# A change to a kernel

A Trainium2 kernel in raw Bass. Each change is traced through the code before it is run; then its result is given, and at the end why.

## The inputs

From the reference program:

~~~python
kernel_name = 'mk_prb_d1_jaxref_r8_3d9be5'
~~~

The reference program's inputs, by name, type and shape:

~~~text
L0_attn_x: float32 [16, 256, 128]
L0_attn_Wq: float32 [8, 8]
L0_attn_Wk: float32 [8, 8]
L0_attn_Wv: float32 [8, 8]
L0_ffn_gate_w: float32 [128, 16]
L0_ffn_gate_b: float32 [16]
L0_ffn_w1: float32 [16, 128, 176]
L0_ffn_b1: float32 [16, 176]
L0_ffn_w3: float32 [16, 128, 176]
L0_ffn_b3: float32 [16, 176]
L0_ffn_w2: float32 [16, 176, 128]
L0_ffn_b2: float32 [16, 128]
L0_ffn_sw1: float32 [128, 352]
L0_ffn_sb1: float32 [352]
L0_ffn_sw3: float32 [128, 352]
L0_ffn_sb3: float32 [352]
L0_ffn_sw2: float32 [352, 128]
L0_ffn_sb2: float32 [128]
~~~

## The kernel

This version passes the check below. Parts that the changes do not touch are left out, as marked.

~~~python
import concourse.bass as bass
from concourse import mybir
from contextlib import ExitStack
ALU = mybir.AluOpType
ACT = mybir.ActivationFunctionType
AX = mybir.AxisListType
F32 = mybir.dt.float32
F32R = mybir.dt.float32r
BF16 = mybir.dt.bfloat16
I32 = mybir.dt.int32
U32 = mybir.dt.uint32
P = 128
C, T = 16, 256
N = C * T
NT = N // P
GT = 4
NG = NT // GT
GW = GT * P
QT = 2 * GT
POOLED = (4, 5)
HT = NT // 2
H, D = 16, 8
NE, F = 16, 176
FH = F // 2
FP = 96
SP3 = 112
F2 = 2 * F
SF = 352
# ... lines 29 to 35 stand in the diff
UP_BANK = (0, 2)
X_BANK, AT_BANK, DN_BANK = (2, 5), (7, 4), 6
ROW = P + 16
TOK, CWT = P + 1, P + 2
RS = N // P + 1
ND = NS - 2 * N // P
NSL = NE * RS + ND
NZ = NE + ND
CL, NC = 2, NT // 2
YX = 8
DONE = (HT, HT + 8, HT + 12, HT + 14, NT)
LV = len(DONE) + 1
TAIL = tuple((c, 2) for c in range(0, C - 2, 2)) + ((C - 2, 1), (C - 1, 1))
# ... lines 49 to 69 stand in the diff
WQ = NE * F2 // NW
NBIAS = NE * F2
K_ID, K_BLK, K_U, K_ONE = 0, 128, 256, 384
K_REV = 512
K_SLOT = K_REV + NE
K_EOFF = K_SLOT + 1
# ... lines 76 to 83 stand in the diff
K_SB = K_GB + NE
K_HL = K_SB + 2 * NB
K_FIN = K_HL + NE
K_FINB = K_FIN + UN
KW = K_FINB + UN
WARM = 9
NY = 2 * N + NZ * P
class Chain:
    def __init__(self, eng, sem):
        self.eng, self.sem, self.base, self.n = eng, sem, 0, 0
    def did(self, ins):
        ins.then_inc(self.sem, 1)
        self.n += 1
    def sync(self, ins=None):
        if ins is not None:
            self.did(ins)
        self.eng.wait_ge(self.sem, self.base + self.n)
# ... lines 101 to 104 left out
def build(nc, d):
    ctx = ExitStack()
    with ctx:
        def sb(name, shape, dt=F32):
            return ctx.enter_context(nc.sbuf_tensor(name, shape, dt))
        def sem(name):
            return ctx.enter_context(nc.semaphore(name))
        xslot = nc.dram_tensor("xslot", (NSL * P, ROW), F32).ap()
# ... lines 113 to 118 stand in the diff
        X = sb("X", [P, NT, P])
        XR = sb("XR", [P, NT, ROW])
        xnT = sb("xnT", [P, N])
# ... lines 122 to 127 left out
        fzb = sb("fzb", [P, NZ * ROW])
        fz = fzb[:]
        xsum = sb("xsum", [P, C])
# ... lines 131 to 135 left out
        gw, gb = kc[:, K_GW:K_GW + NE], kc[0:1, K_GB:K_GB + NE]
        sbc = kc[:, K_SB:K_SB + 2 * NB].rearrange("p (c k) -> p c k", k=2)
        fw = sb("fw", [P, NE * (F2 + 2 * P)])
# ... lines 139 to 144 stand in the diff
        w13l = sb("w13l", [P, NE * F2], F32R)
        rxh = sb("rxh", [P, 4, P], F32R)
        rxl = sb("rxl", [P, 4, P], F32R)
# ... lines 148 to 153 stand in the diff
        gate = sb("gate", [P, 8, NT * NE])
        lg, ex, lg2, m1, m2, eq = (gate[:, k].rearrange("p (t e) -> p t e", e=NE) for k in range(6))
        keep = gate[:, 7, 0:NE * HT].rearrange("p (e t) -> p e t", t=HT)
        Vb = gate[:, 0:4].rearrange("p k w -> p (k w)").rearrange("p (c e) -> p c e", c=C)
        sm = sb("sm", [P, 8, NT])
        se = gate[:, 6, 0:3 * LV * NE].rearrange("p (k w) -> p k w", k=3)
        mxa = sb("mxa", [P, 2 * H])
# ... lines 161 to 167 left out
        fin = sb("fin", [1, len(FINAL) * UN], I32)
        finf = sb("finf", [1, len(FINAL) * UN])
        sS = sb("sS", [P, 2, NB, GW])
        sG = w13l[:].bitcast(F32)[:, 0:2 * NB * GW].rearrange("p (b c w) -> p b c w", b=2, c=NB)
        vS = sb("vS", [C, P])
        def landing(c, w):
            flat, n = (XR[:].rearrange("p t r -> p (t r)"), c) if c < YX else (xnT, c - YX)
            return flat[:, n * 2 * CL * P:(n + w) * 2 * CL * P].rearrange("p (t k e) -> p t k e", k=2, e=P)
# ... lines 176 to 186 stand in the diff
        rev_b = kc[:, K_REV:K_REV + NE].rearrange("p (a e) -> p a e", a=1).to_broadcast([P, HT, NE])
# ... lines 188 to 194 stand in the diff
        s_var, s_std, s_rs, s_xn, s_xp, s_tp, s_xt = (sem(n) for n in ("s_var", "s_std", "s_rs", "s_xn", "s_xp", "s_tp", "s_xt"))
        s_gl, s_y, s_pr, s_m2 = (sem(n) for n in ("s_gl", "s_y", "s_pr", "s_m2"))
        s_lg, s_dl, s_ds, s_exg, s_exa, s_v, s_vs = (sem(n) for n in ("s_lg", "s_dl", "s_ds", "s_exg", "s_exa", "s_v", "s_vs"))
        s_cum, s_tot, s_rk, s_em, s_idx, s_cw, s_pad, s_sl, s_slt = (
            sem(n) for n in ("s_cum", "s_tot", "s_rk", "s_em", "s_idx", "s_cw", "s_pad", "s_sl", "s_slt"))
        s_up, s_sg, s_si, s_sm, s_z, s_za = (sem(n) for n in ("s_up", "s_sg", "s_si", "s_sm", "s_z", "s_za"))
        s_at, s_ax = sem("s_at"), sem("s_ax")
        k_s1, k_r1 = (sem(n) for n in ("k_s1", "k_r1"))
        d_sc = [[[sem(f"d_sc{k}{h}{q}") for q in range(2)] for h in range(2)] for k in range(2)]
        d_rx = [sem(f"d_rx{u}") for u in range(UN)]
        d_y = [sem(f"d_y{u}") for u in range(UN)]
        r_tp, r_xh, r_xl, r_up, r_sg, r_a, r_at, r_att, r_dn, r_y = (
            sem(n) for n in ("r_tp", "r_xh", "r_xl", "r_up", "r_sg", "r_a", "r_at", "r_att", "r_dn", "r_y"))
        d_yl = [sem(f"d_yl{i}") for i in range(len(TAIL))]
        d_o = sem("d_o")
# ... lines 210 to 216 stand in the diff
        y_v = ydram[0:2 * N, :].rearrange("(p t k) e -> p t k e", t=NT, k=2)
        xs_v = xslot.rearrange("(s p) r -> s p r", p=P)
        def steps(run, between={}):
# ... lines 220 to 231 left out
        block = ctx.enter_context(nc.Block(no_gpsimd_drain=True))
        @block.sync
        def _(sp):
# ... lines 235 to 242 stand in the diff
            for g in range(4, NG):
                load_x(g)
            sp.dma_start(wbd[:].rearrange("p a b -> p (a b)"), d["wqk"]).then_inc(l_ws, 16)
# ... lines 246 to 255 stand in the diff
                sp.dma_start(bdram[k].rearrange("(p w) -> p w", p=P), part[:].bitcast(F32)).then_inc(d_bst, 16)
            sp.wait_ge(s_vs, 1)
            sp.dma_start(vdram.rearrange("a (c e) -> (a c) e", c=C), vS[:]).then_inc(d_vs, 16)
            pad = sp.alloc_register("pad")
            sp.wait_ge(s_pad, 1)
            for e in range(NE):
                sp.reg_load(pad, padr[0:1, e:e + 1])
                row = sp.snap(pad, min_val=e * RS * P, max_val=e * RS * P + N)
# ... lines 264 to 267 left out
            sp.dma_start(Vb.rearrange("p c e -> p (c e)"), vdram.to_broadcast([P, C * P])).then_inc(d_vb, 16)
            sp.wait_ge(d_bst, 32)
            sp.wait_ge(d_fill, 16 + 16 * NE)
            sp.dma_start(w13h[WP:P, :].bitcast(F32), bdram[0:1, :]).then_inc(d_bup, 16)
            sp.wait_ge(s_sm, 2 * NB)
            sp.dma_start(w13l[WP:P, :].bitcast(F32), bdram[1:2, :]).then_inc(d_bup, 16)
# ... lines 274 to 277 left out
            held = [sp.alloc_register(f"slot{v}") for v in range(HELD)]
            def load(j, u, used):
                at = slice(j, j + 1) if isinstance(j, int) else bass.ds(j, 1)
                sp.reg_load(held[u % HELD], emi[1:2, at])
                if used is not None:
# ... lines 283 to 289 stand in the diff
                load(u, u, None)
            sp.wait_ge(s_fin, 1)
            last = {}
            for n, i in enumerate(FINAL):
                last[i] = {}
                for j in range(NS - UN, COVER[FINAL[i] - 1]):
                    k = n * UN + j - (NS - UN)
                    last[i][j] = sp.value_load(fin[0:1, k:k + 1], min_val=16 * (j // UN), max_val=16 * (j // UN + 1))
            scattered(1)
            def fetch(i):
                c, w = TAIL[i]
                sp.dma_start(landing(c, w), y_v[:, c * CL:(c + w) * CL, :, :]).then_inc(d_yl[i], 16)
# ... lines 302 to 312 stand in the diff
            def store_added(i):
                c, w = TAIL[i]
                sp.wait_ge(s_l2, 2 * LOOP_ADDS.index(i) + 2)
                sp.dma_start(out_v[:, c:c + w, :],
                             X[:, c * CL:(c + w) * CL, :].rearrange("p (c b) e -> p c (b e)", b=CL)).then_inc(d_o, 16)
            landed(6)
            fetch(6)
            landed(7)
            fetch(7)
            landed(8)
            fetch(8)
            for i in LOOP_ADDS:
                store_added(i)
            for i in (7, 8):
                c, w = TAIL[i]
                sp.wait_ge(s_f2, TAIL_DVE.index(i) + 1)
                sp.dma_start(out_v[:, c:c + w, :],
                             X[:, c * CL:(c + w) * CL, :].rearrange("p (c b) e -> p c (b e)", b=CL)).then_inc(d_o, 16)
            for j in range(NS - UN, NS):
                sp.wait_ge(d_y[j % UN], 16 * (j // UN + 1))
            sp.wait_ge(d_o, 16 * len(TAIL))
        @block.gpsimd
        def _(pool):
# ... lines 336 to 338 left out
            ch.sync(pool.memset(keep, 1.0))
            pool.memset(keep[:, :, 0:1], 0.0).then_inc(k_keep, 1)
# ... lines 341 to 346 stand in the diff
            pool.tensor_copy(obf[:], kc[:, K_ONE:K_ONE + P]).then_inc(k_bf, 1)
            pool.wait_ge(k_fz, 1)
            pool.tensor_copy(fz.rearrange("p (s r) -> p s r", r=ROW)[:, :, TOK:TOK + 1].bitcast(I32),
                             kc[:, K_PAD:K_PAD + NZ].bitcast(I32).rearrange("p (s a) -> p s a", a=1)).then_inc(k_fz, 1)
            ch.did(pool.tensor_copy(XR[:, :, TOK:TOK + 1].bitcast(I32),
                                    kc[:, K_TOK:K_TOK + NT].bitcast(I32).rearrange("p (s a) -> p s a", a=1)))
            ch.did(pool.tensor_copy(alt[:, :, 0:1].bitcast(I32),
                                    kc[:, K_TOK2:K_TOK2 + NT].bitcast(I32).rearrange("p (s a) -> p s a", a=1)))
            pool.wait_ge(l_ws, 16)
            pool.tensor_tensor(wbd[:], wbd[:], kc[:, K_BLK:K_BLK + P].rearrange("p (a b) -> p a b", a=1)
                               .to_broadcast([P, 3, P]), ALU.mult).then_inc(k_wbd, 1)
            for g in POOLED:
                pool.wait_ge(s_rs, g // 2 + 1)
                for t in range(g * GT, (g + 1) * GT):
# ... lines 361 to 366 stand in the diff
                for k in range(2):
                    pool.wait_ge(s_idx, 2 * h + k + 1)
                    pool.wait_ge(s_cw, 2 * h + k + 1)
                    for q in range(2):
                        part = slice(h * HT + q * QT, h * HT + (q + 1) * QT)
# ... lines 372 to 374 left out
                        for t in range(part.start, part.stop):
                            if n in PACE_UP:
# ... lines 377 to 384 stand in the diff
                                                    XR[:, t, :], None).then_inc(d_sc[k][h][q], 16)
                            n += 1
            for p in range(NP):
                pool.wait_ge(r_y, p + 1)
                for j in range(2 * p, 2 * p + width(p)):
                    v = j % UN
                    gate()
                    pool.indirect_dma_start(ydram, bass.IndirectOffsetOnAxis(ap=RX[:, v, TOK:TOK + 1].bitcast(I32), axis=0),
                                            yb[:, v, :], None).then_inc(d_y[v], 16)
        @block.vector
        def _(dve):
            ch = Chain(dve, cd)
            def stats(g):
                dve.wait_ge(l_x[g], 16)
                for t in range(g * GT, (g + 1) * GT):
                    ins = dve.bn_stats(st[:, t, :], X[:, t, :])
                ch.sync(ins)
                for t in range(g * GT, (g + 1) * GT):
                    ins = dve.bn_aggr(mv[:, t, :], st[:, t, :])
                ins.then_inc(s_var, 1)
# ... lines 405 to 408 left out
            def norm(g):
                dve.wait_ge(s_rs, g // 2 + 1)
                for t in range(g * GT, (g + 1) * GT):
                    ins = dve.tensor_scalar(XR[:, t, 0:P], X[:, t, :], mv[:, t, 0:1], rstd[:, t:t + 1],
                                            ALU.subtract, ALU.mult)
                ins.then_inc(s_xn, 1)
            def half(h):
                return slice(h * HT, (h + 1) * HT)
            def flat(v, h):
                return v[:, half(h)].rearrange("p t e -> p (t e)")
            def first(h):
                v = half(h)
                at = PS[:, G_BANK[h], 0:HT * NE].rearrange("p (t e) -> p t e", e=NE)
                dve.wait_ge(s_gl, (h + 1) * NG // 2)
                ch.sync(dve.tensor_reduce(sm[:, MX, v], at, AX.X, ALU.max))
                dve.tensor_tensor(lg[:, v], at, over_e(sm[:, MX, v]), ALU.subtract).then_inc(s_dl, 1)
# ... lines 425 to 431 left out
            def second(h):
                v = half(h)
                dve.tensor_reduce(sm[:, MX2, v], lg2[:, v], AX.X, ALU.max).then_inc(s_m2, 1)
# ... lines 435 to 443 left out
            def weigh(h):
# ... lines 445 to 449 left out
                dve.tensor_tensor(alt[:, v, 1:2], sm[:, CW2, v].rearrange("p (t a) -> p t a", a=1),
                                  XR[:, v, CWT:CWT + 1], ALU.mult).then_inc(s_cw, 1)
            def rank(h):
                dve.wait_ge(k_keep, 1)
                dve.tensor_tensor_scan(cum[:, h].rearrange("p e t -> p (e t)"), keep.rearrange("p e t -> p (e t)"),
                                       mbf[:, h].rearrange("p e t -> p (e t)"), 0.0, ALU.mult, ALU.add).then_inc(s_cum, 1)
            def index(k, h):
# ... lines 457 to 463 left out
                dve.tensor_reduce(idx[:, k, v], eq[:, v], AX.X, ALU.max).then_inc(s_idx, 1)
            dve.memset(eps[:], EPS).then_inc(k_warm, 1)
            dve.memset(prod[:, 0, 0:2 * P], 1.0).then_inc(k_warm, 1)
            dve.memset(sS[96:128, :, 2, :], 1.0).then_inc(k_s1, 1)
# ... lines 468 to 493 left out
            dve.tensor_tensor(blo[:], braw[:], bhi[:].bitcast(F32), ALU.subtract).then_inc(k_bl, 1)
            def slot_table():
                level, ends, left = (se[:, k, :] for k in range(3))
                lv, lf, size = (v.rearrange("p (k e) -> p k e", e=NE) for v in (level, left, sz[:]))
                slot_no = kc[0:NS, K_SLOT:K_SLOT + 1]
                dve.wait_ge(s_tot, 1)
                dve.tensor_tensor(padr[:], PS[0:1, 4, (LV - 1) * NE:LV * NE], kc[0:1, K_EOFF:K_EOFF + NE], ALU.add).then_inc(s_pad, 1)
                ch.sync(dve.tensor_tensor(ntl[:], PS[:, 4, 0:LV * NE], kc[:, K_RND:K_RND + LV * NE], ALU.add))
# ... lines 502 to 504 left out
                ch.did(dve.tensor_tensor(size[:, 1:LV, :], lv[:, 1:LV, :], lv[:, 0:LV - 1, :], ALU.subtract))
                ch.sync(dve.tensor_scalar(left, level, -1.0, float(RS), ALU.mult, ALU.add))
                ch.did(dve.tensor_tensor(lf[:, 1:LV, 0:NE - 1], lf[:, 1:LV, 0:NE - 1], lv[:, 0:LV - 1, 1:NE], ALU.add))
                ch.did(dve.scalar_tensor_tensor(out=lf[:, 0:LV - 1, NE - 1], in0=lv[:, 0:LV - 1, 0], scalar=-float(NE * RS),
                                                in1=lf[:, 0:LV - 1, NE - 1], op0=ALU.add, op1=ALU.add))
                ch.sync(dve.tensor_tensor_scan(ends, kc[:, K_ONE:K_ONE + LV * NE], sz[:], 0.0, ALU.mult, ALU.add))
                ch.sync(dve.tensor_tensor(ge[:, 2, :], slot_no.to_broadcast([NS, LV * NE]), ends[0:NS], ALU.is_ge))
                ch.did(dve.tensor_tensor(ge[:, 0, :], ge[:, 2, :], kc[0:NS, K_STEP:K_STEP + LV * NE], ALU.mult))
                ch.sync(dve.tensor_tensor(ge[:, 1, :], ge[:, 2, :], left[0:NS], ALU.mult))
                ch.sync(dve.tensor_reduce(slf[:], ge[:, 0:2, :], AX.X, ALU.add))
                ch.sync(dve.tensor_scalar(slf[:, 0:1], slf[:, 0:1], float(NE - 1), None, ALU.min))
                dve.tensor_tensor(slf[:, 1:2], slf[:, 1:2], slot_no, ALU.add).then_inc(s_sl, 1)
            def final_waits():
                reach = se[0:1, 1, :].rearrange("p (k e) -> p k e", e=NE)[:, LV - len(FINAL):LV, NE - 1:NE].to_broadcast([1, len(FINAL), UN])
                at = kc[0:1, K_FIN:K_FIN + UN].rearrange("p (a j) -> p a j", a=1).to_broadcast([1, len(FINAL), UN])
                base = kc[0:1, K_FINB:K_FINB + UN].rearrange("p (a j) -> p a j", a=1).to_broadcast([1, len(FINAL), UN])
                ch.sync(dve.tensor_tensor(finf[:].rearrange("p (k j) -> p k j", j=UN), reach, at, ALU.is_gt))
                dve.scalar_tensor_tensor(out=fin[:].rearrange("p (k j) -> p k j", j=UN),
                                         in0=finf[:].rearrange("p (k j) -> p k j", j=UN), scalar=16.0, in1=base,
                                         op0=ALU.mult, op1=ALU.add).then_inc(s_fin, 1)
# ... lines 525 to 527 left out
            def gated(g, b):
                for c, (_, m) in enumerate(SCH):
                    dve.wait_ge(s_si, g * NB + c + 1)
                    dve.tensor_tensor(sS[0:m, b, c, :], sS[0:m, b, c, :], sG[0:m, b, c, :], ALU.mult).then_inc(s_sm, 1)
            def gated_up(g, c):
                m, k, b = SCH[c][1], (c + g) % 2, g % 2
                dve.wait_ge(s_sg, g * NB + c + 2 * NB + 1)
                dve.scalar_tensor_tensor(out=sS[0:m, b, c, :], in0=PS[0:m, 2 + k, :], scalar=sbc[0:m, c, 1:2],
                                         in1=sS[0:m, b, c, :], op0=ALU.add, op1=ALU.mult).then_inc(s_sm, 1)
            def add_z(g):
# ... lines 538 to 558 stand in the diff
                    ch.sync()
                dve.tensor_tensor(prod[:, g % 2, :].rearrange("p (t e) -> p t e", t=GT),
                                  PS[:, 6 + g % 2, :].rearrange("p (t e) -> p t e", t=GT),
                                  XR[:, g * GT:(g + 1) * GT, 0:P], ALU.mult).then_inc(s_pr, 1)
            def tally(g):
                dve.wait_ge(s_pr, g + 1)
                ch.did(dve.tensor_reduce(sc[:, g * GT * H:(g + 1) * GT * H],
                                         prod[:, g % 2, :].rearrange("p (r d) -> p r d", d=D), AX.X, ALU.add))
# ... lines 567 to 573 stand in the diff
                ch.sync(dve.tensor_reduce(mxa[:], sc_v.rearrange("p c r -> p r c"), AX.X, ALU.max))
                dve.tensor_tensor(sd[:], sc_v, mxa[:].rearrange("p (a r) -> p a r", a=1).to_broadcast([P, C, 2 * H]),
                                  ALU.subtract).then_inc(s_ds, 1)
            def shares():
# ... lines 578 to 584 stand in the diff
            first(1)
            add_z(0)
# ... lines 587 to 589 left out
            gated_up(2, 0)
            third(1)
            gated_up(2, 1)
# ... lines 593 to 598 left out
            gated_up(2, 2)
            split(0)
            gated_up(3, 0)
            score(1)
            tally(1)
            gated_up(3, 1)
            split(1)
            score(2)
            slot_table()
            gated_up(3, 2)
            split(2)
# ... lines 610 to 616 left out
            split(3)
            add_z(2)
            gated_up(4, 0)
            gated_up(4, 1)
# ... lines 621 to 623 left out
            gated_up(4, 2)
# ... lines 625 to 628 left out
            split(4)
            add_z(3)
            shares()
            gated_up(5, 0)
# ... lines 633 to 660 stand in the diff
                    dve.wait_ge(r_xh, p + 2)
                    dve.tensor_tensor(rxl[:, q:q + w, :].rearrange("p b e -> p (b e)"), x_bank(p + 1),
                                      rxh[:, q:q + w, :].rearrange("p b e -> p (b e)").bitcast(F32), ALU.subtract).then_inc(r_xl, 1)
                if has(p):
                    q, w = 2 * (p % 2), width(p)
                    dve.wait_ge(r_sg, p + 1)
                    dve.tensor_tensor(ra[:, q:q + w, :], sg[:, q:q + w, :], ups(p, F, F2), ALU.mult).then_inc(r_a, 1)
                if has(p - 2):
                    w, v = width(p - 2), 2 * (p - 2) % UN
                    dve.wait_ge(r_dn, p - 1)
# ... lines 671 to 677 stand in the diff
                c, w = TAIL[i]
                o = X[:, (c + b) * CL:(c + b + 1) * CL, :]
                rows = landing(c, w)[:, b * CL:(b + 1) * CL, k, :]
# ... lines 681 to 684 left out
                dve.tensor_tensor(o, rows, o, ALU.add).then_inc(s_l2 if k else s_l1, 1)
            for p in range(-1, NP + 2):
                if p == 0:
                    dense_six()
# ... lines 689 to 694 stand in the diff
            for n, i in enumerate(TAIL_DVE):
                c, w = TAIL[i]
                o = X[:, c * CL:(c + w) * CL, :]
                dve.wait_ge(d_yl[i], 16)
                dve.tensor_tensor(o, landing(c, w)[:, :, 0, :], o, ALU.add).then_inc(s_f1, 1)
                dve.wait_ge(s_f1, n + 1)
                dve.tensor_tensor(o, o, landing(c, w)[:, :, 1, :], ALU.add).then_inc(s_f2, 1)
        @block.scalar
        def _(act):
            def early(n):
# ... lines 705 to 707 left out
                act.activation(sS[0:m, g, c, :], PS[0:m, EARLY[n % 2][0], :], ACT.Identity, bias=sbc[0:m, c, 0:1]).then_inc(s_sg, 1)
                act.activation(sG[0:m, g, c, :], PS[0:m, EARLY[n % 2][1], :], ACT.Identity, bias=sbc[0:m, c, 1:2]).then_inc(s_sg, 1)
            def silus(g):
                for c, (_, m) in enumerate(SCH):
                    act.wait_ge(s_sg, 2 * (g * NB + c) + 2)
                    act.activation(sS[0:m, g, c, :], sS[0:m, g, c, :], ACT.Silu).then_inc(s_si, 1)
            def shifted_exp(h):
                act.wait_ge(s_dl, h + 1)
                v = slice(h * HT, (h + 1) * HT)
# ... lines 717 to 721 left out
            def copies(g):
                act.wait_ge(s_tp, g + 1)
                for k in range(2):
                    act.activation(xnT[:, g * GW + k * T:g * GW + (k + 1) * T], PS[:, g % 2, k * T:(k + 1) * T],
                                   ACT.Copy, accum_out=xsum[:, 2 * g + k:2 * g + k + 1]).then_inc(s_xt, 1)
# ... lines 727 to 729 left out
            def gates(g, c):
                m, b = SCH[c][1], g % 2
                k = (c + g) % 2
# ... lines 733 to 740 stand in the diff
            act.wait_ge(l_kc, 16)
            copies(0)
# ... lines 743 to 757 left out
            act.wait_ge(l_b, 16)
            act.activation(bhi[:], braw[:], ACT.Copy).then_inc(k_bh, 1)
# ... lines 760 to 764 left out
            act.activation(mbd[:], PS[:, 0, 0:P], ACT.Copy).then_inc(k_mbd, 1)
            act.wait_ge(s_v, 1)
            act.activation(vS[:], PS[0:C, 1, 0:P], ACT.Copy).then_inc(s_vs, 1)
# ... lines 768 to 808 left out
            def run(p):
                if has(p + 1):
                    q, w = 2 * ((p + 1) % 2), width(p + 1)
                    act.wait_ge(r_tp, p + 2)
                    act.activation(rxh[:, q:q + w, :].rearrange("p b e -> p (b e)"), x_bank(p + 1),
                                   ACT.Copy).then_inc(r_xh, 1)
                if has(p):
                    q, w = 2 * (p % 2), width(p)
                    act.wait_ge(r_up, p + 1)
                    act.activation(sg[:, q:q + w, :], ups(p, 0, F), ACT.Silu).then_inc(r_sg, 1)
                if has(p - 1):
                    b, w = (p - 1) % 2, width(p - 1)
                    act.wait_ge(r_at, p)
                    act.activation(raT[0:FH, b, 0:2 * w * P], PS[0:FH, AT_BANK[b], 0:2 * w * P], ACT.Copy).then_inc(r_att, 1)
# ... lines 823 to 826 left out
            act.activation(X[:, c * CL:(c + w) * CL, :].rearrange("p t e -> p (t e)"), PS[:, 0, :], ACT.Copy).then_inc(r_fs, 1)
            act.wait_ge(r_fs, 1)
            act.dma_start(out_v[:, c:c + w, :],
                          X[:, c * CL:(c + w) * CL, :].rearrange("p (c b) e -> p c (b e)", b=CL)).then_inc(d_o, 16)
            c, w = TAIL[TAIL_DVE[0]]
            act.wait_ge(s_f2, 1)
            act.dma_start(out_v[:, c:c + w, :],
                          X[:, c * CL:(c + w) * CL, :].rearrange("p (c b) e -> p c (b e)", b=CL)).then_inc(d_o, 16)
        @block.tensor
        def _(pe):
            def turn(g):
# ... lines 838 to 843 left out
                for t in range(GT):
                    ins = pe.transpose(PS[:, g % 2, t * P:(t + 1) * P], XR[:, g * GT + t, 0:P], ident)
                ins.then_inc(s_tp, 1)
            def bias(h):
                pe.matmul(PS[:, G_BANK[h], 0:HT * NE].rearrange("p (t e) -> p t e", e=NE), kc[0:1, K_ONE:K_ONE + P],
                          gb.rearrange("p (a e) -> p a e", a=1).to_broadcast([1, HT, NE]), start=True, stop=False)
            def logits(g):
                pe.wait_ge(s_xt, 2 * g + 2)
                for t in range(g * GT, (g + 1) * GT):
                    k = t % HT
                    ins = pe.matmul(PS[:, G_BANK[t // HT], k * NE:(k + 1) * NE], xnT[:, t * P:(t + 1) * P], gw, start=False, stop=(k == HT - 1))
                ins.then_inc(s_gl, 1)
            def rank(h):
# ... lines 857 to 860 left out
                pe.matmul(at, obf[0:2, :], eob[:].rearrange("p (e a) -> p e a", a=1).to_broadcast([2, NE, HT]), start=False, stop=False)
                if h:
                    pe.matmul(at, obf[:], cum[:, 0, :, HT - 1:HT].to_broadcast([P, NE, HT]), start=False, stop=False)
                pe.matmul(at, obf[:], cum[:, h], start=False, stop=True).then_inc(s_rk, 1)
            def project(g):
                if g >= 2:
                    pe.wait_ge(s_pr, g - 1)
                for t in range(GT):
                    tile = g * GT + t
                    ins = pe.matmul(PS[:, 6 + g % 2, t * P:(t + 1) * P], xnT[:, tile * P:(tile + 1) * P], mbd[:],
                                    start=True, stop=True)
                ins.then_inc(s_y, 1)
            def up(g, c):
# ... lines 874 to 877 left out
                else:
                    pe.wait_ge(s_sm, g * NB + c - 1)
# ... lines 880 to 893 stand in the diff
                    pe.wait_ge(s_sg, 2 * n - 2)
                xv = xnT[:, (n // NB) * GW:(n // NB + 1) * GW]
                pe.matmul(PS[0:m, EARLY[n % 2][0], :], sw1[:, f:f + m], xv, start=True, stop=True)
                pe.matmul(PS[0:m, EARLY[n % 2][1], :], sw3[:, f:f + m], xv, start=True, stop=True).then_inc(s_up, 1)
            def down(g):
# ... lines 899 to 902 left out
                elif g:
                    pe.wait_ge(s_za, g)
                for t in range(GT):
                    zt = PS[:, 5 if g < 2 else 4, t * P:(t + 1) * P]
                    for c, (_, m) in enumerate(SCH):
                        k = m + (c == NB - 1)
                        ins = pe.matmul(zt, sS[0:k, b, c, t * P:(t + 1) * P], sw2[0:k, c, :], start=(c == 0), stop=(c == NB - 1))
                ins.then_inc(s_z, 1)
# ... lines 911 to 913 left out
            pe.wait_ge(l_kc, 16)
# ... lines 915 to 919 left out
            pe.wait_ge(l_sw, 16)
# ... lines 921 to 941 left out
            pe.wait_ge(s_xt, 2 * NG)
            pe.matmul(PS[:, 0, 0:P], wbd[:, 0, :], wbd[:, 1, :], start=True, stop=True).then_inc(k_mbd, 1)
            pe.matmul(PS[0:C, 1, 0:P], xsum[:], wbd[:, 2, :], start=True, stop=True).then_inc(s_v, 1)
            pe.wait_ge(s_sg, 4 * NB)
            pe.wait_ge(k_s1, 1)
            pe.wait_ge(l_s2, 32)
# ... lines 948 to 954 left out
            pe.wait_ge(s_dl, 2)
            project(1)
# ... lines 957 to 963 stand in the diff
                ins = pe.matmul(at, obf[:], cum[:, 0, :, HT - 1], start=True, stop=(k < 2))
                if k >= 2:
                    ins = pe.matmul(at, obf[:], cum[:, 1, :, DONE[k - 1] - HT - 1], start=False, stop=True)
# ... lines 967 to 1006 stand in the diff
                pe.reg_load(held[j % EHELD], emi[0:1, j:j + 1])
            def expert(j):
                return pe.snap(held[j % EHELD], min_val=0, max_val=NE - 1)
            def run(p):
                if has(p + 1):
                    if has(p):
                        pe.wait_ge(r_xl, p + 1)
                    if p == 0:
                        pe.wait_ge(s_wl, NW)
                    for i in range(width(p + 1)):
                        j = 2 * (p + 1) + i
                        pe.wait_ge(d_rx[j % UN], 16 * (j // UN + 1))
                        ins = pe.transpose(x_bank(p + 1)[:, i * P:(i + 1) * P], RX[:, j % UN, 1:P + 1], ident)
                    ins.then_inc(r_tp, 1)
                if has(p):
                    q = 2 * (p % 2)
                    if p == 0:
                        pe.wait_ge(s_sm, NG * NB)
                        pe.wait_ge(d_bup, 32)
                        pe.wait_ge(l_w2, 16)
                    if not has(p + 1):
                        pe.wait_ge(r_xl, p + 1)
                    for i in range(width(p)):
                        e = expert(2 * p + i)
                        for k, (x, w) in enumerate(((rxh, w13h), (rxl, w13h), (rxh, w13l))):
                            ins = pe.matmul(PS[:, UP_BANK[p % 2] + i, 0:F2], x[:, q + i, :], w[:, bass.ds(e * F2, F2)],
                                            start=(k == 0), stop=(k == 2))
                    ins.then_inc(r_up, 1)
                    if has(p + 1):
                        for i in range(width(p + 1)):
                            read_expert(2 * (p + 1) + i)
                if has(p - 1):
# ... lines 1039 to 1045 stand in the diff
                        for k in range(2):
                            ins = pe.transpose(PS[0:FH, AT_BANK[b], (2 * i + k) * P:(2 * i + k + 1) * P],
                                               ra[:, q + i, k * FH:(k + 1) * FH], ident)
                    ins.then_inc(r_at, 1)
                if has(p - 2):
                    b = p % 2
                    pe.wait_ge(r_att, p - 1)
                    if p > 2:
                        pe.wait_ge(r_y, p - 2)
                    for i in range(width(p - 2)):
                        e = expert(2 * (p - 2) + i)
                        for k in range(2):
                            n = FH + 1 - k
                            ins = pe.matmul(PS[:, DN_BANK, i * P:(i + 1) * P], raT[0:n, b, (2 * i + k) * P:(2 * i + k + 1) * P],
                                            w2[0:n, bass.ds(e * 2 * P + k * P, P)], start=(k == 0), stop=(k == 1))
                    ins.then_inc(r_dn, 1)
            for j in range(width(0)):
# ... lines 1063 to 1068 left out
            pe.matmul(at, ident, X[:, c * CL:(c + w) * CL, :], start=True, stop=False)
            pe.matmul(at, ident, landing(c, w)[:, :, 0, :], start=False, stop=False)
            pe.matmul(at, ident, landing(c, w)[:, :, 1, :], start=False, stop=True).then_inc(r_f, 1)
def constants():
    import numpy as np
    k = np.zeros((P, KW), np.float32)
    i, j = np.arange(P)[:, None], np.arange(P)[None, :]
    k[:, K_ID:K_ID + P] = i == j
    k[:, K_BLK:K_BLK + P] = i // D == j // D
    k[:, K_U:K_U + P] = -1.0 * (i >= j)
    k[:, K_ONE:K_ONE + P] = 1
    k[:, K_REV:K_REV + NE] = NE - np.arange(NE)
    k[:, K_SLOT] = np.arange(P)
    k[:, K_EOFF:K_EOFF + NE] = np.arange(NE) * (RS * P)
    kb = k.view(np.int32)
    kb[:, K_TOK:K_TOK + NT] = (i * NT + np.arange(NT)[None, :]) * 2
    kb[:, K_TOK2:K_TOK2 + NT] = kb[:, K_TOK:K_TOK + NT] + 1
    kb[:, K_PAD:K_PAD + NZ] = 2 * N + np.arange(NZ)[None, :] * P + i
    k[:, K_RND + NE:K_RND + LV * NE] = P - 1
    k[:, K_STEP:K_STEP + LV * NE] = 1
    k[0, K_HL:K_HL + NE] = np.arange(NE) * (RS // 32 * 32 * P)
    k[1, K_HL:K_HL + NE] = np.arange(NE) * (RS % 32 * P)
# ... lines 1091 to 1099 stand in the diff
    a = {n: np.asarray(v) for n, v in inp.items()}
    f = "L0_ffn_"
    w13 = np.concatenate([a[f + "w1"], a[f + "w3"]], axis=2)
    b13 = np.concatenate([a[f + "b1"], a[f + "b3"]], axis=1)
    w2 = np.zeros((FP, NE, 2, P), np.float32)
    w2[0:FH] = a[f + "w2"].reshape(NE, 2, FH, P).transpose(2, 0, 1, 3)
    w2[FH, :, 0] = a[f + "b2"]
    kc = constants()
    kc[:, K_GW:K_GW + NE] = a[f + "gate_w"]
    kc[:, K_GB:K_GB + NE] = a[f + "gate_b"]
    for c, (at, m) in enumerate(SCH):
        for k, n in enumerate(("sb1", "sb3")):
            v = a[f + n][at:at + m]
            kc[0:len(v), K_SB + 2 * c + k] = v
    sw2 = np.zeros((256 + SP3, P), np.float32)
    sw2[0:SF] = a[f + "sw2"]
    sw2[SF] = a[f + "sb2"]
    r = {
        "x": a["L0_attn_x"].reshape(N, P),
        "kc": kc,
        "wqk": np.concatenate([np.tile(a["L0_attn_Wq"], (H, H)), np.tile(a["L0_attn_Wk"], (H, H)),
# ... lines 1121 to 1127 stand in the diff
def program(nc, arrays):
    d = {n: nc.dram_tensor(f"in_{n}", v.shape, mybir.dt.from_np(v.dtype), kind="ExternalInput").ap()
         for n, v in arrays.items()}
    d["out"] = nc.dram_tensor("out_0", (N, P), F32, kind="ExternalOutput").ap()
    build(nc, d)
def kernel(**inputs):
# ... lines 1134 to 1139 left out
    return r.results[0]["out_0"].reshape(C, T, P)
~~~

## The check

Each version is built for the chip and then run in the instruction-level simulator with its race detector on. The run must end, and the outputs must be finite and agree with the reference within bounds. A version can fail by a data race, a semaphore race, a deadlock, NaN or inf, wrong values, a read of memory that it has not written, or a refusal by the build. The simulator fills memory that was never written with NaN and refuses most reads of bytes that still belong to an earlier tile. The race detector takes semaphore waits and drains, with what follows from them, as order. Queue order serves between TensorE's matmuls and transposes, except in the row-tile case below; on another engine it does not order a compute instruction's write after an earlier compute instruction's read, whatever the distance. It also counts as data races, when nothing orders them, two engines on one PSUM bank and 32-partition quadrant, reads included; two matmuls from different row tiles of one tiling mode into one bank and quadrant; and two Pool instructions in which different Q7 cores both read or both write the same 16 partitions, the cores being counted from each operand's start partition. A wait on an engine's compute instruction covers its earlier compute instructions. Most reads of SBUF or PSUM bytes last written under another tensor's name are refused, padding included.

## Change 1, to the kernel above

~~~diff
--- before.py
+++ after.py
@@ -29,7 +29,7 @@
 SCH = [(0, 128), (128, 128), (256, 96)]
 NB = len(SCH)
 NS = (2 * N + NE * (P - 1)) // P
-UN = 12
+UN = 16
 HELD = 4
 EHELD = 8
 NP = (NS + 1) // 2
@@ -49,21 +49,20 @@
 LOOP_ADDS = (0, 1, 2, 3, 4)
 TAIL_PE = 5
 TAIL_DVE = (6, 7, 8)
-ADD_AT = (58, 59, 61, 62, 64, 65, 67, 68, 70, 71, 73, 74, 76, 77, 79, 80, 81, 81, 82, 82)
+ADD_AT = (60, 61, 63, 64, 66, 67, 69, 70, 72, 73, 75, 76, 78, 79, 81, 81, 82, 82, 83, 83)
 COVER = tuple((2 * t * P + NE * (P - 1)) // P for t in DONE)
-FETCH = {59: 0, 61: 1, 63: 2, 65: 3, 74: 4, 76: 5}
+FETCH = {63: (0,), 65: (1,), 67: (2,), 69: (3,), 78: (4, 5)}
 FINAL = {6: 3, 7: 4, 8: 5}
-LOOPED = 60
+LOOPED = 64
+CFRONT = 8
 NW = 11
-KEPT = 4
-RAW = 9
+KEPT = 5
 WP = P - 1
 EARLY = ((2, 3), (5, 6))
 EG = 7
 G_BANK = (4, 7)
 PACE_UP = {0: 4, 1: 5, 4: 6, 14: 8, 18: 9, 20: 10, 23: 11, 25: 12, 27: 13, 42: 16, 43: 17, 48: 18, 49: 19, 54: 20, 56: 21, 58: 22, 59: 23, 62: 24}
 PACE_Y = {12: 1, 17: 2, 22: 3, 28: 4, 29: 5, 34: 6, 35: 7, 37: 8}
-PACE_W = {21: 1, 24: 2, 26: 3, 31: 4, 40: 5, 44: 6, 50: 7, 53: 8, 57: 9, 60: 10}
 PACE_Z = {10: 1, 16: 2, 39: 4, 46: 5, 52: 6}
 EPS = 1e-5
 BIG = 3.0e38
@@ -76,8 +75,7 @@
 K_TOK = K_EOFF + NE
 K_TOK2 = K_TOK + NT
 K_PAD = K_TOK2 + NT
-K_FOLD = K_PAD + NZ
-K_RND = K_FOLD + P
+K_RND = K_PAD + NZ
 K_STEP = K_RND + LV * NE
 K_GW = K_STEP + LV * NE
 K_GB = K_GW + NE
@@ -113,6 +111,7 @@
         ydram = nc.dram_tensor("ydram", (NY, P), F32).ap()
         vdram = nc.dram_tensor("vdram", (1, C * P), F32).ap()
         bdram = nc.dram_tensor("bdram", (2, NBIAS), F32).ap()
+        wdram = nc.dram_tensor("wdram", (1, NBIAS), F32).ap()
         kc = sb("kc", [P, KW])
         lbf = sb("lbf", [P, P], BF16)
         obf = sb("obf", [P, P], BF16)
@@ -139,6 +138,7 @@
         w13 = fw[:, 0:NE * F2]
         w2 = fw[0:FP, NE * F2:NE * (F2 + 2 * P)]
         braw = sb("braw", [P, NBIAS // P])
+        wneg = sb("wneg", [P, NBIAS // P])
         bhi = sb("bhi", [P, NBIAS // P], F32R)
         blo = sb("blo", [P, NBIAS // P], F32R)
         w13h = sb("w13h", [P, NE * F2], F32R)
@@ -148,6 +148,7 @@
         sc = sb("sc", [P, NT * H])
         sd = sb("sd", [P, C, 2 * H])
         pr = sc[:].rearrange("p (c r) -> p c r", c=C)
+        ap = sd[:].rearrange("p (k c) r -> p k (c r)", k=2)
         alt = sb("alt", [P, NT, 2])
         mbf = sb("mbf", [P, 2, NE, HT], BF16)
         cum = sb("cum", [P, 2, NE, HT], BF16)
@@ -176,11 +177,10 @@
         RX = fw[:, 0:UN * ROW].rearrange("p (u r) -> p u r", r=ROW)
         prod_w = prod[:].rearrange("p b w -> p (b w)")
         sg = prod_w[:, 2 * P:2 * P + 4 * F].rearrange("p (b w) -> p b w", b=4)
+        ra = sS[:, 0].rearrange("p c w -> p (c w)")[:, 0:4 * F].rearrange("p (b w) -> p b w", b=4)
         Wk = fw[:, UN * ROW:UN * ROW + (UN + 8) * P]
         yb = Wk[:, 0:UN * P].rearrange("p (u e) -> p u e", e=P)
         raT = Wk[0:FH + 1, UN * P:(UN + 8) * P].rearrange("p (b w) -> p b w", b=2)
-        A_AT = UN * ROW + (UN + 8) * P
-        ra = fw[:, A_AT:A_AT + 4 * F].rearrange("p (b w) -> p b w", b=4)
         PS = ctx.enter_context(nc.psum_tensor("PS", [P, 8, 512], F32))
         MX, MX2, R1, R2, SUM, CW1, CW2 = range(7)
         ident = kc[:, K_ID:K_ID + P]
@@ -188,7 +188,7 @@
         def over_e(col):
             return col.rearrange("p (t a) -> p t a", a=1).to_broadcast([P, HT, NE])
         l_x = [sem(f"l_x{g}") for g in range(NG)]
-        l_kc, l_ws, l_sw, l_s2, l_w13, l_w2, l_b = (sem(n) for n in ("l_kc", "l_ws", "l_sw", "l_s2", "l_w13", "l_w2", "l_b"))
+        l_kc, l_ws, l_sw, l_s2, l_w2, l_b = (sem(n) for n in ("l_kc", "l_ws", "l_sw", "l_s2", "l_w2", "l_b"))
         cd, ca, cp = sem("cd"), sem("ca"), sem("cp")
         k_fz, k_bf, k_wbd, k_mbd, k_bh, k_bl, k_keep, k_warm = (sem(n) for n in ("k_fz", "k_bf", "k_wbd", "k_mbd", "k_bh", "k_bl", "k_keep", "k_warm"))
         d_bst, d_bup, d_fill, d_vs, d_vb = (sem(n) for n in ("d_bst", "d_bup", "d_fill", "d_vs", "d_vb"))
@@ -210,7 +210,8 @@
         r_f, r_fs = sem("r_f"), sem("r_fs")
         s_fin, s_l1, s_l2 = sem("s_fin"), sem("s_l1"), sem("s_l2")
         p_gate = sem("p_gate")
-        s_w, s_wh, s_wl = sem("s_w"), sem("s_wh"), sem("s_wl")
+        s_wh, s_wl = sem("s_wh"), sem("s_wl")
+        l_wn, k_wn, d_wn, d_wb, d_wa = (sem(n) for n in ("l_wn", "k_wn", "d_wn", "d_wb", "d_wa"))
         s_f1, s_f2 = sem("s_f1"), sem("s_f2")
         x_v = d["x"].rearrange("(c p b) e -> p c (b e)", p=P, b=CL)
         out_v = d["out"].rearrange("(c p b) e -> p c (b e)", p=P, b=CL)
@@ -235,8 +236,10 @@
             def load_x(g):
                 sp.dma_start(X[:, g * GT:(g + 1) * GT, :].rearrange("p (c b) e -> p c (b e)", b=CL),
                              x_v[:, g * GT // CL:(g + 1) * GT // CL, :]).then_inc(l_x[g], 16)
-            for g in range(3):
+            for g in range(2):
                 load_x(g)
+            sp.dma_start(wneg[:], d["w13"][WP:P, :].rearrange("a (p w) -> (a p) w", p=P)).then_inc(l_wn, 16)
+            load_x(2)
             sp.dma_start(kc[:], d["kc"]).then_inc(l_kc, 16)
             load_x(3)
             sp.dma_start(sw13[:], d["sw13"]).then_inc(l_sw, 16)
@@ -246,10 +249,13 @@
             sp.dma_start(sw2[:, 0:2, :], d["sw2"][0:256, :].rearrange("(c p) n -> p c n", p=P)).then_inc(l_s2, 16)
             sp.dma_start(sw2[0:SP3, 2, :], d["sw2"][256:256 + SP3, :]).then_inc(l_s2, 16)
             sp.dma_start(braw[:], d["biases"]).then_inc(l_b, 16)
+            sp.wait_ge(k_wn, 1)
+            sp.dma_start(wdram.rearrange("a (p w) -> (a p) w", p=P), wneg[:]).then_inc(d_wn, 16)
             sp.wait_ge(k_fz, 2)
             fz_v = fz.rearrange("p (q r) -> p q r", r=ROW)
             sp.dma_start(xs_v[NE * RS:NSL].rearrange("s p r -> p s r"), fz_v[:, NE:NZ, :]).then_inc(d_fill, 16)
-            sp.dma_start(w13, d["w13"]).then_inc(l_w13, 16)
+            sp.wait_ge(d_wn, 16)
+            sp.dma_start(w13, wdram.to_broadcast([P, NBIAS])).then_inc(d_wb, 16)
             sp.dma_start(w2, d["w2"]).then_inc(l_w2, 16)
             sp.wait_ge(k_bl, 1)
             for k, part in enumerate((bhi, blo)):
@@ -283,7 +289,8 @@
                     sp.wait_ge(d_y[u], 16 * used)
                 sl = sp.snap(held[u % HELD], min_val=0, max_val=NSL - 1)
                 sp.dma_start(RX[:, u, :], xs_v[bass.ds(sl, 1)].rearrange("s p r -> p (s r)")).then_inc(d_rx[u], 16)
-            sp.wait_ge(s_w, KEPT)
+            sp.wait_ge(s_wh, KEPT)
+            sp.wait_ge(s_wl, KEPT)
             sp.wait_ge(s_em, 1)
             scattered(0)
             for u in range(UN):
@@ -302,11 +309,12 @@
             with sp.Fori(1, LOOPED // UN) as it:
                 for u in range(UN):
                     load(it * UN + u, u, it)
-            fetch(FETCH[LOOPED - 1])
+            for i in FETCH[LOOPED - 1]:
+                fetch(i)
             for j in range(LOOPED, NS):
                 load(j, j % UN, j // UN)
-                if j in FETCH:
-                    fetch(FETCH[j])
+                for i in FETCH.get(j, ()):
+                    fetch(i)
             def landed(i):
                 for j in range(NS - UN, COVER[FINAL[i] - 1]):
                     sp.wait_ge(d_y[j % UN], last[i][j])
@@ -341,6 +349,8 @@
             pool.memset(fz, 0.0).then_inc(k_fz, 1)
             pool.memset(XR[:, :, CWT + 1:ROW], 0.0)
             pool.memset(XR[:, :, P:P + 1], 1.0)
+            pool.wait_ge(l_wn, 16)
+            pool.tensor_scalar(wneg[:], wneg[:], -1.0, None, ALU.mult).then_inc(k_wn, 1)
             pool.wait_ge(l_kc, 16)
             pool.tensor_copy(lbf[:], kc[:, K_U:K_U + P])
             pool.tensor_copy(eob[:], kc[0:2, K_HL:K_HL + NE])
@@ -361,6 +371,8 @@
                     ins = pool.tensor_scalar(XR[:, t, 0:P], X[:, t, :], mv[:, t, 0:1], rstd[:, t:t + 1],
                                              ALU.subtract, ALU.mult)
                 ins.then_inc(s_xp, 1)
+            pool.wait_ge(d_wb, 16)
+            pool.dma_start(w13, d["w13"], accum_op=ALU.add, max_dma_last_dim=NBIAS).then_inc(d_wa, 16)
             ch.sync()
             n = 0
             for h in range(2):
@@ -377,8 +389,6 @@
                                 pool.wait_ge(s_up, PACE_UP[n])
                             if n in PACE_Y:
                                 pool.wait_ge(s_y, PACE_Y[n])
-                            if n in PACE_W:
-                                pool.wait_ge(s_w, PACE_W[n])
                             if n in PACE_Z:
                                 pool.wait_ge(s_z, PACE_Z[n])
                             pool.indirect_dma_start(xslot, bass.IndirectOffsetOnAxis(ap=idx[:, k, t:t + 1], axis=0),
@@ -538,21 +548,31 @@
                 dve.wait_ge(s_z, g + 1)
                 v = X[:, g * GT:(g + 1) * GT, :].rearrange("p t e -> p (t e)")
                 dve.tensor_tensor(v, PS[:, 5 if g < 2 else 4, :], v, ALU.add).then_inc(s_za, 1)
-            def attend(g, z_in):
-                for k in range(2):
-                    c = g * 2 + k
-                    prv = PS[:, 6, c * 2 * H:(c + 1) * 2 * H].rearrange("p (b h) -> p b h", b=2).rearrange(
-                        "p b (h a) -> p b h a", a=1).to_broadcast([P, 2, H, D])
-                    vbv = Vb[:, c:c + 1, :].rearrange("p a (h e) -> p a h e", h=H).to_broadcast([P, 2, H, D])
-                    ins = dve.tensor_tensor(PS[:, 7, k * 2 * P:(k + 1) * 2 * P].rearrange("p (b h e) -> p b h e", b=2, h=H),
-                                            prv, vbv, ALU.mult)
-                ins.then_inc(s_at, 1)
-                dve.wait_ge(s_at, g + 1)
-                if z_in:
-                    dve.wait_ge(s_za, g + 1)
+            def attend_product(g, k):
+                c = g * 2 + k
+                prv = pr[:, c, :].rearrange("p (b h) -> p b h", b=2).rearrange(
+                    "p b (h a) -> p b h a", a=1).to_broadcast([P, 2, H, D])
+                vbv = Vb[:, c:c + 1, :].rearrange("p a (h e) -> p a h e", h=H).to_broadcast([P, 2, H, D])
+                return dve.tensor_tensor(ap[:, k, :].rearrange("p (b h e) -> p b h e", b=2, h=H), prv, vbv, ALU.mult)
+            def attend(g):
+                attend_product(g, 0)
+                attend_product(g, 1).then_inc(s_at, 2)
+                dve.wait_ge(s_at, 2 * g + 2)
+                dve.wait_ge(s_za, g + 1)
                 v = X[:, g * GT:(g + 1) * GT, :].rearrange("p t e -> p (t e)")
-                dve.tensor_tensor(v, PS[:, 7, :], v, ALU.add).then_inc(s_ax, 1)
-                dve.wait_ge(s_ax, g + 1)
+                dve.tensor_tensor(v, ap[:].rearrange("p k w -> p (k w)"), v, ALU.add).then_inc(s_ax, 2)
+                dve.wait_ge(s_ax, 2 * g + 2)
+            def attend_late(n):
+                c = CFRONT + n // 2
+                if n % 2 == 0:
+                    if c >= CFRONT + 2:
+                        dve.wait_ge(s_ax, c - 1)
+                    attend_product(c // 2, c % 2).then_inc(s_at, 1)
+                else:
+                    dve.wait_ge(s_at, c + 1)
+                    dve.wait_ge(s_za, c // 2 + 1)
+                    v = X[:, c * CL:(c + 1) * CL, :].rearrange("p t e -> p (t e)")
+                    dve.tensor_tensor(v, ap[:, c % 2, :], v, ALU.add).then_inc(s_ax, 1)
             def score(g):
                 dve.wait_ge(s_y, g + 1)
                 if g >= 2:
@@ -567,7 +587,7 @@
             def split(q):
                 dve.wait_ge(s_wh, q + 1)
                 cols = slice(q * WQ, (q + 1) * WQ)
-                dve.tensor_tensor(w13l[0:WP, cols], PS[0:WP, 5, 0:WQ], w13h[0:WP, cols].bitcast(F32), ALU.subtract).then_inc(s_wl, 1)
+                dve.tensor_tensor(w13l[0:WP, cols], w13[0:WP, cols], w13h[0:WP, cols].bitcast(F32), ALU.subtract).then_inc(s_wl, 1)
             def shift_scores():
                 ch.sync()
                 sc_v = sc[:].rearrange("p (c r) -> p c r", c=C)
@@ -578,7 +598,7 @@
                 dve.wait_ge(s_exa, 1)
                 ch.sync(dve.tensor_reduce(mxa[:], pr.rearrange("p c r -> p r c"), AX.X, ALU.add))
                 ch.sync(dve.reciprocal(mxa[:], mxa[:]))
-                ch.sync(dve.tensor_tensor(PS[:, 6, :].rearrange("p (c r) -> p c r", c=C), pr,
+                ch.sync(dve.tensor_tensor(pr, pr,
                                           mxa[:].rearrange("p (a r) -> p a r", a=1).to_broadcast([P, C, 2 * H]), ALU.mult))
                 dve.wait_ge(d_vb, 16)
             gated(0, 0)
@@ -633,28 +653,24 @@
             gated_up(5, 1)
             split(5)
             add_z(4)
-            attend(0, True)
+            attend(0)
             gated_up(5, 2)
-            attend(1, True)
+            attend(1)
             split(6)
             gated_up(6, 0)
-            attend(2, True)
-            attend(3, True)
+            attend(2)
+            attend(3)
             split(7)
             gated_up(6, 1)
-            attend(4, True)
             gated_up(6, 2)
             split(8)
             add_z(5)
             gated_up(7, 0)
-            attend(5, True)
             gated_up(7, 1)
             split(9)
-            dve.wait_ge(s_w, RAW)
+            gated_up(7, 2)
+            split(10)
             dve.memset(Wk[64:96, UN * P:(UN + 8) * P], 1.0).then_inc(k_r1, 1)
-            gated_up(7, 2)
-            attend(6, False)
-            split(10)
             def run(p):
                 if has(p + 1):
                     q, w = 2 * ((p + 1) % 2), width(p + 1)
@@ -671,7 +687,6 @@
                     dve.tensor_tensor(yb[:, v:v + w, :], PS[:, DN_BANK, 0:w * P].rearrange("p (b e) -> p b e", e=P),
                                       RX[:, v:v + w, CWT:CWT + 1].to_broadcast([P, w, P]), ALU.mult).then_inc(r_y, 1)
             def dense_six():
-                attend(7, False)
                 add_z(6)
             def add_rows(n):
                 i, b, k = LOOP_ADDS[n // 4], n // 2 % 2, n % 2
@@ -689,6 +704,9 @@
                 if p == 1:
                     add_z(7)
                 run(p)
+                if 2 <= p < 2 + C - CFRONT:
+                    attend_late(2 * p - 4)
+                    attend_late(2 * p - 3)
                 for n, at in enumerate(ADD_AT):
                     if at // 2 == p:
                         add_rows(n)
@@ -733,8 +751,10 @@
                 act.wait_ge(s_up, g * NB + c + 1)
                 act.activation(sS[0:m, b, c, :], PS[0:m, k, :], ACT.Silu, bias=sbc[0:m, c, 0:1]).then_inc(s_sg, 1)
             def high(q):
-                act.wait_ge(s_w, q + 1)
-                act.activation(w13h[0:WP, q * WQ:(q + 1) * WQ], PS[0:WP, 5, 0:WQ], ACT.Copy).then_inc(s_wh, 1)
+                if q == 0:
+                    act.wait_ge(d_wa, 16)
+                cols = slice(q * WQ, (q + 1) * WQ)
+                act.activation(w13h[0:WP, cols], w13[0:WP, cols], ACT.Copy).then_inc(s_wh, 1)
             act.wait_ge(k_warm, 1)
             act.activation(eps[:, 1:2], eps[:, 0:1], ACT.Sqrt)
             deviation(0)
@@ -880,14 +900,6 @@
                 xv = xnT[:, g * GW:(g + 1) * GW]
                 pe.matmul(PS[0:m, k, :], sw1[:, f:f + m], xv, start=True, stop=True)
                 pe.matmul(PS[0:m, 2 + k, :], sw3[:, f:f + m], xv, start=True, stop=True).then_inc(s_up, 1)
-            def fold(q):
-                if q:
-                    pe.wait_ge(s_wl, q)
-                else:
-                    pe.wait_ge(l_w13, 16)
-                    pe.wait_ge(s_za, 2)
-                pe.matmul(PS[:, 5, 0:WQ], kc[:, K_FOLD:K_FOLD + P], w13[:, q * WQ:(q + 1) * WQ],
-                          start=True, stop=True).then_inc(s_w, 1)
             def early(n):
                 f, m = SCH[n % NB]
                 if n >= 2:
@@ -957,7 +969,6 @@
             up(2, 2)
             rank(1)
             up(3, 0)
-            fold(0)
             pe.wait_ge(s_idx, 4)
             for k in range(LV):
                 at = PS[:, 4, k * NE:(k + 1) * NE]
@@ -967,40 +978,30 @@
             ins.then_inc(s_tot, 1)
             project(2)
             up(3, 1)
-            fold(1)
             up(3, 2)
-            fold(2)
             up(4, 0)
             project(3)
             pe.wait_ge(s_sl, 1)
             pe.matmul(PS[0:2, 4, LV * NE:LV * NE + NS], slf[:], ident[0:NS, 0:NS], start=True, stop=True).then_inc(s_slt, 1)
             project(4)
             up(4, 1)
-            fold(3)
             down(2)
             project(5)
             project(6)
             up(4, 2)
             project(7)
             down(3)
-            fold(4)
             up(5, 0)
             up(5, 1)
-            fold(5)
             down(4)
             up(5, 2)
             up(6, 0)
-            fold(6)
             down(5)
-            fold(7)
             up(6, 1)
             up(6, 2)
-            fold(8)
             up(7, 0)
             up(7, 1)
-            fold(9)
             up(7, 2)
-            fold(10)
             pe.wait_ge(s_sm, NG * NB - 1)
             held = [pe.alloc_register(f"expert{v}") for v in range(EHELD)]
             def read_expert(j):
@@ -1039,7 +1040,7 @@
                     q, b = 2 * ((p - 1) % 2), (p - 1) % 2
                     pe.wait_ge(r_a, p)
                     if p == 1:
-                        pe.wait_ge(s_ax, NG)
+                        pe.wait_ge(s_pr, NG)
                     if p == 2:
                         pe.wait_ge(s_za, NG)
                     for i in range(width(p - 1)):
@@ -1091,9 +1092,6 @@
     k[:, K_STEP + NE - 1:K_STEP + (LV - 1) * NE:NE] = 1 - NE
     k[0, K_FIN:K_FIN + UN] = np.arange(NS - UN, NS)
     k[0, K_FINB:K_FINB + UN] = np.arange(NS - UN, NS) // UN * 16
-    kf = k[:, K_FOLD:K_FOLD + P]
-    kf[np.arange(1, P), np.arange(P - 1)] = 1
-    kf[0, 0:P - 1] = -1
     return k
 def arrays_of(inp):
     import numpy as np
@@ -1121,7 +1119,7 @@
                                np.tile(a["L0_attn_Wv"].T, (H, H))], axis=1),
         "biases": b13.reshape(P, NBIAS // P),
         "sw13": np.concatenate([a[f + "sw1"], a[f + "sw3"]], axis=1), "sw2": sw2,
-        "w13": w13.transpose(1, 0, 2).reshape(P, NE * F2),
+        "w13": np.roll(w13.transpose(1, 0, 2).reshape(P, NE * F2), -1, axis=0),
         "w2": w2.reshape(FP, NE * 2 * P),
     }
     return {n: np.ascontiguousarray(v) for n, v in r.items()}
~~~

### Trace

1. Hunks in order.
 - UN goes 12→16; ADD_AT, FETCH (now tuples), LOOPED 64, CFRONT and KEPT 5 are set; RAW, PACE_W and K_FOLD go.
 - `wdram` (DRAM) and `wneg` [128,44] are new.
 - `ap` is a view of `sd`. `ra` moves from `fw` to `sS[:,0]`. `Wk` now starts at 16*144.
 - Semaphores l_w13 and s_w go; l_wn, k_wn, d_wn, d_wb and d_wa are added.
 - SP loads `wneg`, stores it to `wdram`, broadcasts that into `w13`. Pool negates `wneg` and accumulates `d["w13"]` onto `w13`.
 - SP's first RX loads wait on s_wh and s_wl.
 - `attend` uses SBUF instead of PSUM banks 6 and 7, and its last four chunk pairs are now spread over the run loop.
 - `split` and `high` read `w13` instead of bank 5. `fold` is removed from PE.
 - The memset of `Wk[64:96, ...]` loses its wait and comes after `split(10)`.
 - PE at p == 1 waits on s_pr. The host rolls w13 rows by -1.

2. Values of the fold replacement. The old matrix gave row j = w[j+1]-w[0] for j < 127. Now the rolled array has w[j+1] in row j and w[0] in row 127, which is WP. `wneg` loads row WP, Pool multiplies it by -1, SP broadcasts it, and the accumulate adds w[j+1]. The result is the same difference, and neither `split` nor `high` reads row 127 of `w13`, since both use 0:WP.

3. Is the chain of DMAs ordered? `sp.wait_ge(k_wn, 1)` stands before the store, `sp.wait_ge(d_wn, 16)` before the broadcast, `pool.wait_ge(d_wb, 16)` before the accumulate, and `act.wait_ge(d_wa, 16)` before `high(0)`. The Trainium skill's DMA page warns that an accumulate holds nothing between its read and its write, so a semaphore is needed; d_wb supplies it. Accumulation is a GpSimd-queue feature, which is the queue used. What the builder does with `max_dma_last_dim=NBIAS` is not stated.

4. Can this chain block? SP waits for k_wn, then k_fz 2, both incremented by Pool before Pool reaches d_wb. Pool's POOLED norms in between need s_rs, which depends on x loads issued earlier. No cycle appears.

5. Layout of `fw`, width 16*(352+256) = 9728, with w13 in columns 0:5632. RX takes 0:2304. Wk takes 2304:5376. yb is 2304:4352 and raT 4352:5376. Everything stays below w2 at 5632.

6. Can an RX load overwrite raw weights still being read? WQ = 5632/11 = 512; five chunks cover 0:2560, beyond 2304. SP waits for s_wh 5 and s_wl 5, so both readers of those chunks have finished.

7. yb and raT writes. yb is first written in DVE `run(2)` after r_dn; PE's matmuls come after `pe.wait_ge(s_wl, NW)`, so all splits are behind that chain. raT is written by ACT after r_at, also behind it. These are ordered.

8. The memset: `dve.memset(Wk[64:96, UN*P:(UN+8)*P], 1.0)`, with UN*P = 2048, so fw columns 4352:5376 on partitions 64..95. Who reads those bytes last? The new `split`: `dve.tensor_tensor(w13l[0:WP, cols], w13[0:WP, cols], ...)`. `split(8)` reads 4096:4608, `split(9)` 4608:5120, `split(10)` 5120:5632, all on partitions 0..126. Columns 5120:5376 on partitions 64..95 are shared by `split(10)` and the memset.

9. Does anything order that read before the write? The hunk shows `split(9)`, `gated_up(7, 2)`, `split(10)`, memset, with nothing between the last two. `split(10)` waits on s_wh 11 before its own read; that covers ACT's `high(10)` read, not its own. It increments s_wl, on which DVE does not wait here. The check says queue order on an engine other than TensorE does not order a compute instruction's write after an earlier compute instruction's read, at any distance. The old code read PSUM in `split` and guarded PE's reads of w13 with `dve.wait_ge(s_w, RAW)`; that reader is gone and the new one is DVE itself. This is a write after read with no order, on every schedule.

10. `ra` in `sS[:, 0]`: is down(6) still reading it? At p == 0 `dense_six()` runs `add_z(6)`, which waits for s_z 7, before `run(0)` writes ra. PE has then finished reading buffer 0.

11. `attend`: `ap` aliases `sd`, whose ACT reader is behind `s_exa`. `attend(3)` ends at s_at = s_ax = 8. In the late form c = 8 raises s_at to 9 and waits for 9; c = 9 uses the other half; c = 10 waits for s_ax 9, so half 0 is free. The last, c = 15, waits for s_ax 14 and for s_za 8, given by `add_z(7)` at p == 1. No overwrite is left open.

12. Bank 7 at p == 1: the banks' last users are project(7) and DVE's product into `prod`, counted by s_pr NG. Since `attend` no longer writes bank 7, the replacement wait is sufficient.

13. Slot loop: NS = (8192+2032)//128 = 79; Fori(1, 4) covers loads 16..63, then 64..78. FETCH keys 63, 65, 67, 69 and 78 are all reached, with tuples iterated.

14. Weighing. Values, layout, slots and the DMA chain hold up. The certain fault is the unguarded DVE memset over columns `split(10)` has just read, so a data race is the expected report. A build refusal of the accumulate's arguments is the lesser possibility.

Verdict before the run: it fails with a data race (chance of passing: 7 in 100).

### Result

The version failed with a data race.

~~~text
RaceCondition: Single-core race (core 0)
WRITE(fw) without proper synchronization with prior op READ(fw) which is DVE instruction #227, but this WRITE is only synchronized with DVE instructions through #225.
Prior Instruction I-2164 : DVE TensorTensor wait:S[s_wh]>=10 out=[dt.float32r@w13l_set+4608:[[5632, 127], [1, 512]]] in=[dt.float32@fw_set+4608:[[9728, 127], [1, 512]], dt.float32@w13h_set+4608:[[5632, 127], [1, 512]]] op=AluOpType.subtract  update:S[s_wl]++1
Current Instruction I-2169 : DVE Memset out=[dt.float32@fw_set+626944:[[9728, 32], [1, 1024]]] mode=Const constant=1065353216  update:S[k_r1]++1
~~~

## Trying a fix

Step 9 found this fault. The WRITE is the `Wk[64:96, ...]` memset, I-2169; the READ, DVE #227 with `s_wh` at 10, is `split(9)`, whose columns 4608:5120 lie in 4352:5376. `split(10)` is equally exposed. DVE must wait for `s_wl` to reach `NW`.

~~~diff
--- before.py
+++ after.py
@@ -671,4 +671,5 @@
             gated_up(7, 2)
             split(10)
+            dve.wait_ge(s_wl, NW)
             dve.memset(Wk[64:96, UN * P:(UN + 8) * P], 1.0).then_inc(k_r1, 1)
             def run(p):
~~~

Each of the eleven `split` calls adds one to `s_wl`, so the count 11 exists before the memset and the wait cannot block. It closes the reads of `split(8)`, `split(9)` and `split(10)`, and places the later `yb` writes behind every split too. The risk left is a second fault in the run loop, in the late attention or the wider slot ring, which the first report stopped short of; the counts there hold on paper. Chance of passing: 86 in 100.

The patched version passed the check.

The pass confirms that the fault is gone and that the later parts the forecast doubted hold under the check; the patched version was not run on a chip. The wait for `NW` = 11 cures the fault: `split(10)` reads 5120:5632, which overlaps the memset, so no smaller count serves. It newly orders only `split(9)` and `split(10)`: `split(8)` stands before DVE #225, through which the message already counts the memset as synchronized. It keeps the whole change.

## Why change 1 failed

The deciding rule is the check's: queue order on DVE does not order a write after an earlier read. In the passing kernel PE's `fold` read `w13`, and `dve.wait_ge(s_w, RAW)` protected the memset.

On a chip, likely only the checker objects: by the model on the Trainium skill's Vector engine page, the memset, whose output starts in quadrant 2 after `split(10)`'s in quadrant 0, is held until earlier Vector instructions finish.

The trace in hindsight. The forecast was right. Steps 8 and 9 decided it, with the overlap, the missing wait and the rule on DVE order, and they hold under the check. They closed on `split(10)`, which is equally unordered, while the message names `split(9)`; step 8 had listed that split's columns but did not carry them on. Step 11's statement about the ACT reader of `sd` and step 12's list of users of bank 7 rest partly on left-out lines. Step 3's doubt about `max_dma_last_dim=NBIAS` is settled for this check, since the patched version builds and passes with it.

To carry over. When a change moves a buffer's reader from one engine to another, check each later overwrite of those bytes against the new reader: on any engine but TensorE, a compute instruction's write on the same queue as a compute instruction that reads them still needs, for this check, a wait or drain that orders it after that read. A wait on the read's own semaphore serves, and so does one on a later compute instruction of that engine, or a chain of waits that leads back to one, as already ordered `split(8)` here.
